# A change to a kernel

A Trainium2 kernel in raw Bass. Each change is traced through the code before it is run; then its result is given, and at the end why.

## The inputs

The reference program's inputs, by name, type and shape:

~~~text
x: float32 [2, 512, 512]
ctx_512: float32 [2, 1024, 128]
L0_xattn_Wq: float32 [2048, 512]
L0_xattn_w_kc_q: float32 [16, 128, 384]
L0_xattn_w_kc_kv: float32 [16, 128, 128]
L0_xattn_W_qr: float32 [16, 384, 64]
L0_xattn_W_kr: float32 [16, 128, 64]
L0_xattn_Wo: float32 [512, 2048]
L0_ffn_gate_w: float32 [2048, 512]
L0_ffn_gate_b: float32 [2048]
L0_ffn_val_w: float32 [2048, 512]
L0_ffn_val_b: float32 [2048]
L0_ffn_out_w: float32 [512, 2048]
L0_ffn_out_b: float32 [512]
~~~

## The kernel

This version passes the check below. Parts that the changes do not touch are left out, as marked.

~~~python
from contextlib import ExitStack
import numpy as np
import concourse.bass as bass
from concourse import mybir
ALU = mybir.AluOpType
ACT = mybir.ActivationFunctionType
AX = mybir.AxisListType.X
F32 = mybir.dt.float32
F32R = mybir.dt.float32r
BF16 = mybir.dt.bfloat16
P = 128
B, S, L = 2, 512, 1024
D = 512
H, K, DC, DQ, R = 16, 128, 128, 384, 64
HID = 2048
KD = D // P
CQ = DQ // P
U = S // P
# ... lines 19 to 24 stand in the diff
    return ("part", k, n, group)
SCORE = ("S",)
A0, A1, V1, V0, C0, C1 = ("A", 0, "next"), ("A", 1, "next"), ("V", 1, "last"), ("V", 0), ("C", 0, "next"), ("C", 1, "next")
STEPS = (
    (SCORE, part(0, 2, A0), ("T", 7, 0, "last"), part(1, 2, A0), ("T", 7, 1, "last")),
    (SCORE, ("K", 1, 0), part(0, 4, V1), ("B", 0, 0, "next"), part(1, 4, V1), ("B", 0, 1, "next"),
# ... lines 31 to 43 left out
SPLIT_KINDS = "ACKMVT"
LONG_KINDS = "ACV"
RING = 3
class Head:
    def __init__(self, number, i=None):
        self.number, self.i = number, i
    def after(self, per_head, count):
        fixed = self.number * per_head + count
        return fixed if self.i is None else self.i * (2 * per_head) + fixed
    def plus(self, n):
        return Head(self.number + n, self.i)
# ... lines 55 to 60 left out
def steps_of(first=False, last=False):
# ... lines 62 to 70 left out
def count(groups, kinds):
    return sum(g[0] in kinds for g in groups)
# ... lines 73 to 78 left out
    def __init__(self, head, kind="middle"):
        self.head, self.kind = head, kind
        self.first, self.last = kind == "first", kind == "last"
# ... lines 82 to 107 left out
        at, bank = self.order.index(group), self.bank[group]
# ... lines 109 to 112 left out
        order = [g for g, _ in self.before]
        mine = group[:-1] if self.first else group
        return order.index(mine) + 1 - len(order)
WQ, WC, WRK, WVO = range(4)
LOTS = (D, DQ, CQ * R + R, D + DC)
# ... lines 118 to 122 left out
        last = nc.vector.bn_aggr(mv[:, u, :], stats[:, u, :])
# ... lines 124 to 131 left out
def attention_setup(nc, x_in, ctx_in, cos_k, sin_k, cos_q, sin_q, t):
    with ExitStack() as ctx:
        sb = lambda name, shape, dt=F32: ctx.enter_context(nc.sbuf_tensor(name, shape, dt))
        sem = lambda name: ctx.enter_context(nc.semaphore(name))
        normed = sb("normed", [P, NU, D])
# ... lines 137 to 142 left out
        mv = sb("mv", [P, NU, 2])
        root = sb("root", [P, NU])
        var_eps = sb("var_eps", [P, NU])
        rstd = sb("rstd", [P, NU])
        tmp = sb("tmp", [P, NU])
# ... lines 148 to 151 left out
        chain, normed_ready = sem("chain"), sem("normed_ready")
# ... lines 153 to 161 left out
        with nc.Block() as block:
            @block.sync
            def _(sp):
                sp.dma_start(kv[:], ctx_in.rearrange("b (c p) d -> p (b c) d", p=P)).then_inc(kv_loaded, 16)
                sp.dma_start(tab_cos[:], cos_k).then_inc(tables, 16)
                sp.dma_start(tab_sin[:], sin_k).then_inc(tables, 16)
                sp.dma_start(t["cos"][:], cos_q).then_inc(q_tables, 16)
                sp.dma_start(t["sin"][:], sin_q).then_inc(q_tables, 16)
                sp.wait_ge(q_tables, 32)
            @block.gpsimd
            def _(pool):
# ... lines 173 to 179 left out
                half = DC // 2
# ... lines 181 to 198 left out
            def _(act):
                x_tiles = x_in.rearrange("b (u p) d -> p (b u) d", p=P)
                for q in range(4):
                    act.dma_start(t["acc"][:, 2 * q:2 * q + 2, :], x_tiles[:, 2 * q:2 * q + 2, :]).then_inc(x_loaded, 16)
                act.wait_ge(var_ready, 1)
                nc.scalar.activation(root[:], var_eps[:], ACT.Sqrt).then_inc(root_ready, 1)
                for n in range(TILES):
                    act.wait_ge(turned_full, n + 1)
                    out = x_slot(t["x_hi"], n) if n < NU else k_slot(t["kt_hi"], n - NU)
                    nc.scalar.copy(out, tile_of(turned, n)).then_inc(turned_hi, 1)
            @block.vector
            def _(dve):
                links = [0]
                def link(ins):
                    links[0] += 1
                    ins.then_inc(chain, 1)
                    dve.wait_ge(chain, links[0])
# ... lines 216 to 219 left out
                for u in range(NU):
                    nc.vector.tensor_scalar(normed[:, u, :], t["acc"][:, u, :], mv[:, u, 0:1], rstd[:, u:u + 1],
                                            ALU.subtract, ALU.mult).then_inc(normed_ready, 1)
                for n in range(TILES):
                    dve.wait_ge(turned_hi, n + 1)
                    hi, out = ((x_slot(t["x_hi"], n), x_slot(t["x_lo"], n)) if n < NU else
                               (k_slot(t["kt_hi"], n - NU), k_slot(t["kt_lo"], n - NU)))
                    nc.vector.tensor_tensor(out, tile_of(turned, n), hi.bitcast(F32), ALU.subtract).then_inc(turned_lo, 1)
            @block.tensor
            def _(pe):
                pe.wait_ge(ident_ready, 2)
                for n in range(TILES):
                    if n < NU:
                        pe.wait_ge(normed_ready, n + 1)
                    else:
                        pe.wait_ge(kv_rotated, (n - NU) // (TILES // 2 - NU // 2) + 1)
                    if n >= 6:
                        pe.wait_ge(turned_lo, n - 5)
                    for c in range(4):
                        src = (normed[:, n, c * P:(c + 1) * P] if n < NU else
# ... lines 240 to 261 stand in the diff
        pt = [sb(f"pt_{x}", [P, LC, S], F32R) for x in ("hi", "lo")]
        cv = [sb(f"cv_{x}", [P, S], F32R) for x in ("hi", "lo")]
        neg_max, sums, inv = sb("neg_max", [P, NU]), sb("sums", [P, NU]), sb("inv", [P, NU])
        scores = ps("scores", [P, 2, L])
        banks = ps("banks", [P, RING + 1, 512])
        loaded = sem("loaded")
        split_hi = sem("split_hi")
        wq_ready, wc_ready, wr_ready, wk_ready = sem("wq_ready"), sem("wc_ready"), sem("wr_ready"), sem("wk_ready")
        wv_ready, wo_ready = sem("wv_ready"), sem("wo_ready")
        rot_sum, rot_hi, rot_ready = sem("rot_sum"), sem("rot_hi"), sem("rot_ready")
# ... lines 272 to 283 stand in the diff
            if group[-1] == "next":
                return p.head.plus(1), group[:-1]
            if group[-1] == "last":
                return p.head.plus(-1), group[:-1]
            return p.head, group
        def turned_at(group):
            _, u, half = group
# ... lines 291 to 299 stand in the diff
                        sp.wait_ge(wo_ready, h.after(1, 0))
                elif lot == WC:
                    sp.wait_ge(wq_ready, h.after(1, 1))
                elif lot == WRK:
                    sp.wait_ge(wc_ready, h.after(1, 1))
                else:
                    sp.wait_ge(wk_ready, h.after(1, 1))
                src = pack[bass.ds(h.after(4, lot), 1), :, 0:LOTS[lot]].rearrange("o p n -> (o p) n")
                sp.dma_start(load[:, 0:LOTS[lot]], src).then_inc(loaded, 16)
            def prepare(p):
                for lot in (WQ, WC, WRK, WVO):
                    load_lot(p.head, lot)
# ... lines 312 to 325 stand in the diff
                if h.i is not None:
                    apart()
                nc.gpsimd.tensor_scalar(dst[0], src, 1.0, 0.0, ALU.mult, ALU.add).then_inc(split_hi, 1)
                pool.wait_ge(split_hi, h.after(6, nth + 1))
                return nc.gpsimd.tensor_tensor(dst[1], src, dst[0].bitcast(F32), ALU.subtract)
            def lot_loaded(h, lot):
                pool.wait_ge(loaded, h.after(64, 16 * (lot + 1)))
            def split_wq(h):
                lot_loaded(h, WQ)
                split(h, 0, [w[:].rearrange("p c k -> p (c k)") for w in wq], load[:, 0:D]).then_inc(wq_ready, 1)
            def split_wc(h):
                lot_loaded(h, WC)
                split(h, 1, [w[:] for w in wc], load[:, 0:DQ]).then_inc(wc_ready, 1)
# ... lines 339 to 349 left out
            def rotate(h, b, c, rot_free):
                n = 3 * b + c
                total, hi, lo = rot_cos[:, c, :], rot[0][:, c, :], rot[1][:, c, :]
                nc.gpsimd.tensor_tensor(total, total, rot_sin[:, c, :], ALU.add).then_inc(rot_sum, 1)
# ... lines 354 to 358 left out
                nc.gpsimd.tensor_scalar(hi, total, 1.0, 0.0, ALU.mult, ALU.add).then_inc(rot_hi, 1)
                pool.wait_ge(rot_hi, h.after(6, n + 1))
                nc.gpsimd.tensor_tensor(lo, total, hi.bitcast(F32), ALU.subtract).then_inc(rot_ready, 1)
            def prepare(p):
                split_wq(p.head)
                split_wc(p.head)
                split_wr_wk(p.head)
                split_wv_wo(p.head)
                for b in range(B):
                    for c in range(CQ):
                        pool.wait_ge(group_read, p.full(("B", b, max(c, 1))))
                        rotate(p.head, b, c, p.full(("C", 0)) if b else None)
# ... lines 371 to 378 stand in the diff
                    rotate(nxt, 0, c, None)
                pool.wait_ge(group_full, p.full(("K", 1, 1)))
                split_wr_wk(nxt)
                pool.wait_ge(group_full, p.full(("M",)))
                split_wv_wo(nxt)
                for c in range(CQ):
                    pool.wait_ge(group_read, p.full(("B", 1, max(c, 1), "next")))
# ... lines 386 to 394 stand in the diff
                kind, src = group[0], banks[:, p.bank[marked], :]
                if kind == "A":
                    out = q[0][:]
                elif kind == "C":
                    out = qr[:, group[1], :]
                elif kind == "K":
                    out = kr[0][:, group[1], group[2] * 512:(group[2] + 1) * 512]
                elif kind == "M":
                    out = m[0][:]
                elif kind == "V":
                    out = cv[0][:]
                else:
                    out, src = pt[0][turned_at(group)], rows3(src)
                nc.scalar.copy(out, src).then_inc(group_hi, 1)
            def exponentials(p, u):
                act.wait_ge(max_ready, p.head.after(NU, u + 1))
                if u >= 2:
                    act.wait_ge(group_full, p.full(("T", u - 2, 1)))
                elif not p.first:
                    act.wait_ge(group_full, p.read(p.earlier(("T", 6, 1))) if u == 0 else p.full(("T", 7, 1, "last")))
                nc.scalar.activation(probs[:, u % 2, :], scores[:, u % 2, :], ACT.Exp, bias=neg_max[:, u:u + 1],
                                     accum_out=sums[:, u:u + 1]).then_inc(exp_ready, 1)
            def outside(p):
                for g in p.order:
                    if g[0] in SPLIT_KINDS:
                        high_part(p, g)
            def period(p):
                for u, step in enumerate(p.steps):
                    for item in step:
                        if item == SCORE:
# ... lines 425 to 433 stand in the diff
                src = banks[:, bank, :]
                if kind in SPLIT_KINDS:
                    dve.wait_ge(group_hi, p.hi(marked))
                    if kind == "C":
                        low = qr[R:2 * R, group[1], :]
                        return nc.vector.tensor_tensor(low, banks[R:2 * R, bank, :], low.bitcast(F32), ALU.subtract)
# ... lines 440 to 447 left out
                    else:
                        pair, src = [x[turned_at(group)] for x in pt], rows3(src)
                    return nc.vector.tensor_tensor(pair[1], src, pair[0].bitcast(F32), ALU.subtract)
                if kind == "B":
                    _, b, c = group
# ... lines 453 to 456 left out
                    nc.vector.tensor_tensor(rot_cos[:, c, :], src, t["cos"][:, c, :], ALU.mult)
                    if c < 2:
                        return nc.vector.tensor_tensor(rot_sin[:, 1 - c, :], src, t["sin"][:, c, :], ALU.mult)
                    nc.vector.tensor_tensor(rot_sin[0:64, c, :], banks[64:128, bank, :], t["sin"][64:128, c, :], ALU.mult)
                    return nc.vector.tensor_tensor(rot_sin[64:128, c, :], banks[0:64, bank, :], t["sin"][0:64, c, :], ALU.mult)
                _, b, j = group
                if j == 0:
                    dve.wait_ge(exp_ready, h.after(NU, U * (b + 1)))
                    nc.vector.reciprocal(inv[:, U * b:U * (b + 1)], sums[:, U * b:U * (b + 1)]).then_inc(inv_ready, 1)
# ... lines 466 to 468 left out
                return nc.vector.scalar_tensor_tensor(out=t["acc"][:, u, :], in0=src, scalar=inv[:, u:u + 1],
                                                      in1=t["acc"][:, u, :], op0=ALU.mult, op1=ALU.add)
            def row_max(h, u):
                dve.wait_ge(scores_full, h.after(NU, u + 1))
                nc.vector.tensor_reduce(neg_max[:, u:u + 1], scores[:, u % 2, :], AX, ALU.max,
                                        negate=True).then_inc(max_ready, 1)
            def outside(p):
                for g in p.order:
                    take_out(p, g).then_inc(group_read, 1)
            def period(p):
                for u, step in enumerate(p.steps):
                    for item in step:
                        if item == SCORE:
                            row_max(p.head, u)
# ... lines 483 to 490 stand in the diff
                return mm
            def products(p, marked, k=0, parts=1):
                h, group = owner(p, marked)
                kind, out = group[0], banks[:, p.bank[marked], :]
                mark = marked[len(group):]
                free = p.bank_free(marked)
# ... lines 497 to 537 left out
                else:
                    _, u, half = group
# ... lines 540 to 542 left out
                        mm = nc.tensor.transpose(out[:, c * P:(c + 1) * P], probs[:, u % 2, at:at + P], t["ident"][:])
                if k == parts - 1:
                    mm.then_inc(group_full, 1)
            def score_tile(p, u):
# ... lines 547 to 551 left out
                else:
                    pe.wait_ge(group_read, p.read(p.earlier(("K", 0, 1, "next")), p.earlier(C0)))
# ... lines 554 to 560 left out
            def outside(p):
                for g in p.order:
                    products(p, g)
            def period(p):
                for u, step in enumerate(p.steps):
                    for item in step:
                        if item == SCORE:
                            score_tile(p, u)
                        elif item[0] == "part":
                            products(p, item[3], item[1], item[2])
# ... lines 571 to 670 stand in the diff
                    if u >= 2:
                        pe.wait_ge(xt_ready, u - 1)
                    for c in range(KD):
# ... lines 674 to 684 stand in the diff
                def link(ins):
# ... lines 686 to 744 stand in the diff
        sem = lambda name: ctx.enter_context(nc.semaphore(name))
        NH = HID // 512
        NP = 2 * NH
        HC = HID // P
        gate, val, sigma = sb("gate", [P, HID]), sb("val", [P, HID]), sb("sigma", [P, HID])
# ... lines 750 to 756 left out
        gv_full, gv_read = sem("gv_full"), sem("gv_read")
        silu_ready, hidden_ready, h_range = sem("silu_ready"), sem("hidden_ready"), sem("h_range")
        h_lifted, h_rounded = sem("h_lifted"), sem("h_rounded")
        ht_full, ht_ready, out_full, out_done, stored = sem("ht_full"), sem("ht_ready"), sem("out_full"), sem("out_done"), sem("stored")
# ... lines 761 to 763 left out
        def run(engine, tile, after):
            tile(Head(0), 0)
            tile(Head(1), 1)
            with engine.Fori(0, (NU - 2) // 2) as i:
                for odd in range(2):
                    tile(Head(2 + odd, i), 2)
            after(Head(NU - 2), Head(NU - 1))
        def acc(u):
# ... lines 772 to 776 left out
        block = ctx.enter_context(nc.Block())
        @block.tensor
        def _(pe):
# ... lines 780 to 790 left out
                    mm = nc.tensor.transpose(ps_h[:, c * P:(c + 1) * P], h_quant[:, c * P:(c + 1) * P], t["ident_b"][:])
# ... lines 792 to 804 left out
            def after(h6, h7):
                for h in (h6, h7):
                    turn(h)
                    contract(h)
            run(pe, tile, after)
        @block.vector
        def _(dve):
            def scale(h, n, before):
                dst, b, sc = ((gate, t["gate_b"], t["x_gate"]), (val, t["val_b"], t["x_val"]))[n % 2]
# ... lines 814 to 819 left out
            def range_of(h):
                one = slice(h.number % 2, h.number % 2 + 1)
# ... lines 822 to 827 left out
                nc.vector.tensor_scalar(h_out[:, one], h_gamma[:, one], t["gamma"][:, 2:3], None, ALU.mult)
                nc.vector.reciprocal(h_scale[:, one], h_gamma[:, one]).then_inc(h_range, 1)
            def round_down(h):
                dve.wait_ge(h_lifted, h.after(1, 1))
                nc.vector.tensor_scalar(h_quant[:], hidden[:, h.number % 2, :], MAGIC + 127, MAGIC, ALU.min,
                                        ALU.subtract).then_inc(h_rounded, 1)
# ... lines 834 to 837 left out
            def finish(h):
                one = slice(h.number % 2, h.number % 2 + 1)
                dve.wait_ge(out_full, h.after(1, 1))
                tile = acc(h.after(1, 0))
                nc.vector.scalar_tensor_tensor(out=tile, in0=ps_o[:], scalar=h_out[:, one],
                                               in1=tile, op0=ALU.mult, op1=ALU.add).then_inc(out_done, 1)
# ... lines 844 to 854 left out
            def after(h6, h7):
                copy_ht(h6)
                range_of(h7)
                finish(h6)
                round_down(h7)
                copy_ht(h7)
                finish(h7)
            run(dve, tile, after)
        @block.scalar
        def _(act):
            def silu(h, n, before):
                act.wait_ge(gv_read, h.after(NP, 2 * n + 1))
                nc.scalar.activation(sigma[:, part_of(n)], gate[:, part_of(n)], ACT.Silu).then_inc(silu_ready, 1)
            def lift(h):
                s = h.number % 2
                act.wait_ge(h_range, h.after(3, 3))
                nc.scalar.activation(hidden[:, s, :], hidden[:, s, :], ACT.Identity, bias=t["magic"][:],
                                     scale=h_scale[:, s:s + 1]).then_inc(h_lifted, 1)
            def tile(h, before):
                for n in range(NH):
                    silu(h, n, before)
                    if before and n == 1:
                        lift(h.plus(-1))
            run(act, tile, lambda h6, h7: lift(h7))
        @block.gpsimd
        def _(pool):
            def tile(h, before):
                for n in range(NH):
                    pool.wait_ge(silu_ready, h.after(NH, n + 1))
                    pool.wait_ge(gv_read, h.after(NP, 2 * n + 2))
                    if before == 2 and n == 0:
                        pool.wait_ge(h_rounded, h.after(1, -1))
                    nc.gpsimd.tensor_tensor(hidden[:, h.number % 2, part_of(n)], sigma[:, part_of(n)],
                                            val[:, part_of(n)], ALU.mult).then_inc(hidden_ready, 1)
            run(pool, tile, lambda h6, h7: None)
        @block.sync
        def _(sp):
            def tile(h, before):
                if before == 2:
                    store(h.plus(-2))
            def store(h):
                sp.wait_ge(out_done, h.after(1, 1))
                dst = out_tiles[bass.ds(h.after(1, 0), 1), :, :].rearrange("o p d -> (o p) d")
                sp.dma_start(dst, acc(h.after(1, 0))).then_inc(stored, 16)
            def after(h6, h7):
                store(h6)
                store(h7)
                sp.wait_ge(stored, 16 * NU)
            run(sp, tile, after)
def xattn_ffn(nc, x, ctx_in, pack, gate_w, val_w, out_w, gate_b, val_b, out_b,
              cos_q, sin_q, cos_k, sin_k, out):
# ... lines 906 to 929 stand in the diff
    f = np.arange(length, dtype=np.float32)[:, None] * inv[None, :]
    sin, cos = (np.repeat(g(f), 2, axis=-1).astype(np.float32) for g in (np.sin, np.cos))
    signed = np.concatenate([-sin[:, :dim // 2], sin[:, dim // 2:]], axis=-1)
    return cos, signed
ORDER = np.concatenate([np.arange(0, 128), np.arange(192, 320), np.arange(128, 192), np.arange(320, 384)])
def kernel(**inputs):
# ... lines 936 to 938 left out
    wq = w["L0_xattn_Wq"].reshape(H, K, KD, P).transpose(0, 3, 2, 1).reshape(H, P, D)
    wo = w["L0_xattn_Wo"].reshape(D, H, K).transpose(1, 2, 0)
    wc = w["L0_xattn_w_kc_q"][:, :, ORDER]
    wr = w["L0_xattn_W_qr"][:, ORDER, :].reshape(H, CQ, P, R).transpose(0, 2, 1, 3).reshape(H, P, CQ * R)
    wrk = np.concatenate([wr, w["L0_xattn_W_kr"]], axis=2)
    wvo = np.concatenate([wo, w["L0_xattn_w_kc_kv"]], axis=2)
    pack = np.zeros((H + 1, 4, P, max(LOTS)), np.float32)
    for lot, a in enumerate((wq, wc, wrk, wvo)):
# ... lines 947 to 969 left out
~~~

## The check

Each version is built for the chip and then run in the instruction-level simulator with its race detector on. The run must end, and the outputs must be finite and agree with the reference within bounds. A version can fail by a data race, a semaphore race, a deadlock, NaN or inf, wrong values, a read of memory that it has not written, or a refusal by the build. The simulator fills memory that was never written with NaN and refuses most reads of bytes that still belong to an earlier tile. The race detector takes semaphore waits and drains, with what follows from them, as order. Queue order serves between TensorE's matmuls and transposes, except in the row-tile case below; on another engine it does not order a compute instruction's write after an earlier compute instruction's read, whatever the distance. It also counts as data races, when nothing orders them, two engines on one PSUM bank and 32-partition quadrant, reads included; two matmuls from different row tiles of one tiling mode into one bank and quadrant; and two Pool instructions in which different Q7 cores both read or both write the same 16 partitions, the cores being counted from each operand's start partition. A wait on an engine's compute instruction covers its earlier compute instructions. Most reads of SBUF or PSUM bytes last written under another tensor's name are refused, padding included.

## Change 1, to the kernel above

~~~diff
--- before.py
+++ after.py
@@ -19,6 +19,10 @@
 NU = B * U
 LC = L // P
 NK = B * LC
+RAW_PARTS = 4
+RAW_LOTS = 3 * RAW_PARTS
+RAW_WIDTH = HID * KD // RAW_PARTS
+RAW_EARLY = 10
 EPS = 1e-5
 MAGIC = 1.5 * 2.0 ** 23
 def part(k, n, group):
@@ -240,22 +244,27 @@
                                kv_cos[:, (n - NU) * 4 + c, :])
                         mm = nc.tensor.transpose(turned[:, n % 6, c * P:(c + 1) * P], src, t["ident"][:])
                     mm.then_inc(turned_full, 1)
-def attention_heads(nc, pack, t):
+def raw_lot(sources, n):
+    src = sources[n // RAW_PARTS]
+    k = src.shape[1] // RAW_PARTS
+    return src[:, n % RAW_PARTS * k:(n % RAW_PARTS + 1) * k, :]
+def attention_heads(nc, pack, sources, t, early, raw):
     with ExitStack() as ctx:
         sb = lambda name, shape, dt=F32: ctx.enter_context(nc.sbuf_tensor(name, shape, dt))
         sem = lambda name: ctx.enter_context(nc.semaphore(name))
         ps = lambda name, shape: ctx.enter_context(nc.psum_tensor(name, shape, F32))
-        load = sb("load", [P, max(LOTS)])
-        wq = [sb(f"wq_{x}", [P, KD, K], F32R) for x in ("hi", "lo")]
-        wc = [sb(f"wc_{x}", [P, DQ], F32R) for x in ("hi", "lo")]
-        wr = [sb(f"wr_{x}", [P, CQ, 2, R], F32R) for x in ("hi", "lo")]
+        sbe = lambda name, shape, dt=F32: early.enter_context(nc.sbuf_tensor(name, shape, dt, side="right"))
+        load = sbe("load", [P, max(LOTS)])
+        wq = [sbe(f"wq_{x}", [P, KD, K], F32R) for x in ("hi", "lo")]
+        wc = [sbe(f"wc_{x}", [P, DQ], F32R) for x in ("hi", "lo")]
+        wr = [sbe(f"wr_{x}", [P, CQ, 2, R], F32R) for x in ("hi", "lo")]
         wk = [sb(f"wk_{x}", [P, 1, 2, R], F32R) for x in ("hi", "lo")]
         wv = [sb(f"wv_{x}", [P, DC], F32R) for x in ("hi", "lo")]
         wo = [sb(f"wo_{x}", [P, D], F32R) for x in ("hi", "lo")]
         m = [sb(f"m_{x}", [P, D], F32R) for x in ("hi", "lo")]
-        q = [sb(f"q_{x}", [P, S], F32R) for x in ("hi", "lo")]
-        rot_cos, rot_sin = sb("rot_cos", [P, CQ, S]), sb("rot_sin", [P, CQ, S])
-        rot = [sb(f"rot_{x}", [P, CQ, S], F32R) for x in ("hi", "lo")]
+        q = [sbe(f"q_{x}", [P, S], F32R) for x in ("hi", "lo")]
+        rot_cos, rot_sin = sbe("rot_cos", [P, CQ, S]), sbe("rot_sin", [P, CQ, S])
+        rot = [sbe(f"rot_{x}", [P, CQ, S], F32R) for x in ("hi", "lo")]
         qr = sb("qr", [P, B, S], F32R)
         kr = [sb(f"kr_{x}", [P, B, L], F32R) for x in ("hi", "lo")]
         probs = sb("probs", [P, 2, L])
@@ -272,12 +281,15 @@
         group_full, group_hi, group_read = sem("group_full"), sem("group_hi"), sem("group_read")
         scores_full, max_ready, exp_ready = sem("scores_full"), sem("max_ready"), sem("exp_ready")
         inv_ready = sem("inv_ready")
-        def run(engine, prepare, period, finish):
+        raw_loaded = [sem(f"raw_loaded{n}") for n in range(RAW_EARLY)]
+        summed = sem("summed")
+        def most_heads(engine, prepare, period, finish):
             prepare(Period(Head(0), "prepare"))
             period(Period(Head(0), "first"))
             with engine.Fori(0, (H - 2) // 2) as i:
                 for odd in range(2):
                     period(Period(Head(1 + odd, i)))
+        def last_head(engine, prepare, period, finish):
             period(Period(Head(H - 1), "last"))
             finish(Period(Head(H - 1), "finish"))
         def owner(p, group):
@@ -291,9 +303,7 @@
             return (slice(None), slice(4 * half, 4 * half + 4), slice(u % U * P, (u % U + 1) * P))
         def rows3(x):
             return x.rearrange("p (c s) -> p c s", c=4)
-        block = ctx.enter_context(nc.Block())
-        @block.sync
-        def _(sp):
+        def sync_heads(sp):
             def load_lot(h, lot):
                 if lot == WQ:
                     if h.i is not None or h.number:
@@ -312,14 +322,12 @@
                 for lot in (WQ, WC, WRK):
                     load_lot(p.head.plus(1), lot)
             def period(p):
-                if p.last:
-                    return
                 load_lot(p.head.plus(1), WVO)
                 for lot in (WQ, WC, WRK):
                     load_lot(p.head.plus(2), lot)
-            run(sp, prepare, period, lambda p: sp.wait_ge(loaded, p.head.after(64, 16 * (4 + 3))))
-        @block.gpsimd
-        def _(pool):
+            most_heads(sp, prepare, period, None)
+            sp.wait_ge(loaded, Head(H - 1).after(64, 16 * (4 + 3)))
+        def gpsimd_heads(pool):
             def apart():
                 pool.nop(nofuse=True)
             def split(h, nth, dst, src):
@@ -371,8 +379,6 @@
                 split_wq(p.head.plus(1))
                 split_wc(p.head.plus(1))
             def period(p):
-                if p.last:
-                    return
                 nxt = p.head.plus(1)
                 for c in range(CQ):
                     pool.wait_ge(group_read, p.full(("B", 0, max(c, 1), "next")))
@@ -386,9 +392,8 @@
                     rotate(nxt, 1, c, p.full(C0))
                 split_wq(p.head.plus(2))
                 split_wc(p.head.plus(2))
-            run(pool, prepare, period, lambda p: None)
-        @block.scalar
-        def _(act):
+            most_heads(pool, prepare, period, None)
+        def scalar_heads(act, run):
             def high_part(p, marked):
                 act.wait_ge(group_full, p.full(marked))
                 _, group = owner(p, marked)
@@ -425,9 +430,23 @@
                             exponentials(p, u)
                         elif done_by(item) and done_by(item)[0] in SPLIT_KINDS:
                             high_part(p, done_by(item))
-            run(act, outside, period, outside)
-        @block.vector
-        def _(dve):
+                    if p.last and u:
+                        add_up(u - 1)
+            def finish(p):
+                for g in p.order:
+                    if g[0] == "V":
+                        for n in range(U * B - 1, RAW_EARLY):
+                            add_up(n)
+                    if g[0] in SPLIT_KINDS:
+                        high_part(p, g)
+            def add_up(n):
+                act.wait_ge(raw_loaded[n], 16)
+                if n:
+                    act.wait_ge(summed, n)
+                nc.scalar.activation(t["scratch"][:], t["raw_early"][:, n, :], ACT.Abs,
+                                     accum_out=t["partial"][:, n:n + 1]).then_inc(summed, 1)
+            run(act, outside, period, finish)
+        def vector_heads(dve, run):
             def take_out(p, marked):
                 h, group = owner(p, marked)
                 bank, kind = p.bank[marked], group[0]
@@ -483,8 +502,7 @@
                         elif done_by(item):
                             take_out(p, done_by(item)).then_inc(group_read, 1)
             run(dve, outside, period, outside)
-        @block.tensor
-        def _(pe):
+        def tensor_heads(pe, run):
             def three(out, ws, xs, first=True, last=True):
                 for n, (a, c) in enumerate(((0, 0), (0, 1), (1, 0))):
                     mm = nc.tensor.matmul(out, ws[a], xs[c], start=first and n == 0, stop=last and n == 2)
@@ -571,100 +589,147 @@
                         else:
                             products(p, item)
             run(pe, outside, period, outside)
-def ffn_weights(nc, gate_w, val_w, out_w, gate_b, val_b, out_b, t):
+        with nc.Block() as block:
+            @block.sync
+            def _(sp):
+                sync_heads(sp)
+            @block.gpsimd
+            def _(pool):
+                gpsimd_heads(pool)
+            @block.scalar
+            def _(act):
+                scalar_heads(act, most_heads)
+            @block.vector
+            def _(dve):
+                vector_heads(dve, most_heads)
+            @block.tensor
+            def _(pe):
+                tensor_heads(pe, most_heads)
+        early.close()
+        t["raw_early"] = raw.enter_context(nc.sbuf_tensor("raw_early", [P, RAW_EARLY, RAW_WIDTH], F32, side="right"))
+        t["scratch"] = sb("scratch", [P, RAW_WIDTH], BF16)
+        with nc.Block() as block:
+            @block.sync
+            def _(sp):
+                for n in range(RAW_EARLY):
+                    src = raw_lot(sources, n)
+                    dst = t["raw_early"][:, n, :].rearrange("p (c n) -> p c n", c=src.shape[1])
+                    sp.dma_start(dst, src).then_inc(raw_loaded[n], 16)
+            @block.scalar
+            def _(act):
+                scalar_heads(act, last_head)
+            @block.vector
+            def _(dve):
+                vector_heads(dve, last_head)
+            @block.tensor
+            def _(pe):
+                tensor_heads(pe, last_head)
+def ffn_weights(nc, sources, gate_b, val_b, out_b, t):
     with ExitStack() as ctx:
         sb = lambda name, shape, dt=F32: ctx.enter_context(nc.sbuf_tensor(name, shape, dt))
         sem = lambda name: ctx.enter_context(nc.semaphore(name))
-        PARTS, WIDTH = 4, HID * KD // 4
-        LOTS_ALL = 3 * PARTS
-        adds = ["scalar" if n % 3 else "vector" for n in range(LOTS_ALL)]
-        rounds = [("scalar", "vector", "gpsimd", "scalar")[n % PARTS] for n in range(LOTS_ALL)]
-        raw = sb("raw", [P, LOTS_ALL, WIDTH])
-        scratch = sb("scratch", [P, 2, WIDTH], BF16)
-        partial, partial3 = sb("partial", [P, LOTS_ALL]), sb("partial3", [P, 3])
+        by_pool = (3, 7, 9)
+        by_act = [n for n in range(RAW_LOTS) if n not in by_pool]
+        late = range(RAW_EARLY, RAW_LOTS)
+        LO, HI = 0, NU // 2
+        raw_late = sb("raw_late", [P, len(late), RAW_WIDTH])
+        partial3, inv_gamma = sb("partial3", [P, 3]), sb("inv_gamma", [P, 3])
         ones, minus_magic = sb("ones", [P, P]), sb("minus_magic", [P, 1])
-        inv_gamma = sb("inv_gamma", [P, 3])
         stats, root, mv = sb("stats2", [P, NU, 6]), sb("root2", [P, NU]), sb("mv2", [P, NU, 2])
-        var_eps, tmp, rstd = sb("var_eps2", [P, NU]), sb("tmp2", [P, NU]), sb("rstd2", [P, NU])
-        normed = sb("normed2", [P, 2, D])
+        var_eps, tmp, rstd, shift = (sb(n, [P, NU]) for n in ("var_eps2", "tmp2", "rstd2", "shift"))
+        normed = sb("normed2", [P, NU, D])
         quant = sb("quant", [P, 2, D], BF16)
         x_max, x_scale = sb("x_max", [P, NU]), sb("x_scale", [P, NU])
         total = ctx.enter_context(nc.psum_tensor("total", [P, 3], F32))
         ps_x = ctx.enter_context(nc.psum_tensor("ps_x", [P, 2, 1024], BF16))
-        loaded = [sem(f"raw_loaded{n}") for n in range(LOTS_ALL)]
+        loaded = [sem(f"late_loaded{n}") for n in late]
         biases, ones_ready, total_ready, chain = sem("biases"), sem("ones_ready"), sem("total_ready"), sem("chain2")
-        summed_act, summed_dve, partial_ready = sem("summed_act"), sem("summed_dve"), sem("partial_ready")
-        gamma_ready, lifted, clipped, ternary = sem("gamma_ready"), sem("lifted"), sem("clipped"), sem("ternary_ready")
-        own_act, own_pool = sem("own_act"), sem("own_pool")
+        late_sum_act, late_sum_dve, partial_ready, gamma_ready = sem("late_sum_act"), sem("late_sum_dve"), sem("partial_ready"), sem("gamma_ready")
+        lifted, dropped, ternary = sem("lifted"), sem("dropped"), sem("ternary_ready")
+        pool_lifted, pool_clipped = sem("pool_lifted"), sem("pool_clipped")
         stats_seen, var_ready, root_ready = sem("stats_seen2"), sem("var_ready2"), sem("root_ready2")
+        shift_ready, normed_ready, scale_ready, x_lifted = sem("shift_ready"), sem("normed_ready2"), sem("scale_ready"), sem("x_lifted")
         quant_ready, xt_full, xt_ready, ident_b, biased = sem("quant_ready"), sem("xt_full"), sem("xt_ready"), sem("ident_b"), sem("biased")
-        normed_all = sem("normed_all")
-        sources = [w.rearrange("(c p) n -> p c n", p=P) for w in (gate_w, val_w, out_w)]
-        def lots(who):
-            return [n for n in range(LOTS_ALL) if rounds[n] == who]
+        def lot(n):
+            return raw_late[:, n - RAW_EARLY, :] if n in late else t["raw_early"][:, n, :]
         def ternary_lot(n):
-            return t["ternary"][:, n // PARTS, n % PARTS * WIDTH:(n % PARTS + 1) * WIDTH]
+            return t["ternary"][:, n // RAW_PARTS, n % RAW_PARTS * RAW_WIDTH:(n % RAW_PARTS + 1) * RAW_WIDTH]
         with nc.Block() as block:
             @block.sync
             def _(sp):
-                for n in range(LOTS_ALL):
-                    src = sources[n // PARTS]
-                    k = src.shape[1] // PARTS
-                    dst = raw[:, n, :].rearrange("p (c n) -> p c n", c=k)
-                    sp.dma_start(dst, src[:, n % PARTS * k:(n % PARTS + 1) * k, :]).then_inc(loaded[n], 16)
+                for k, n in enumerate(late):
+                    src = raw_lot(sources, n)
+                    sp.dma_start(lot(n).rearrange("p (c n) -> p c n", c=src.shape[1]), src).then_inc(loaded[k], 16)
                 sp.dma_start(t["out_b"][:], out_b.partition_broadcast(P)).then_inc(biases, 16)
                 sp.dma_start(t["gate_b"][:], gate_b.partition_broadcast(P)).then_inc(biases, 16)
                 sp.dma_start(t["val_b"][:], val_b.partition_broadcast(P)).then_inc(biases, 16)
             @block.gpsimd
             def _(pool):
+                nc.gpsimd.memset(ones[:], 1.0)
                 nc.gpsimd.memset(t["magic"][:], MAGIC)
-                nc.gpsimd.memset(minus_magic[:], -MAGIC)
-                nc.gpsimd.memset(ones[:], 1.0).then_inc(ones_ready, 1)
+                nc.gpsimd.memset(minus_magic[:], -MAGIC).then_inc(ones_ready, 1)
                 nc.gpsimd.tensor_copy(t["ident_b"][:], t["ident"][:]).then_inc(ident_b, 1)
+                def lift_and_clip(k, n):
+                    w = n // RAW_PARTS
+                    pool.wait_ge(gamma_ready, w + 1)
+                    nc.gpsimd.tensor_scalar(lot(n), lot(n), inv_gamma[:, w:w + 1], MAGIC, ALU.mult,
+                                            ALU.add).then_inc(pool_lifted, 1)
+                    pool.wait_ge(pool_lifted, k + 1)
+                    nc.gpsimd.tensor_scalar(lot(n), lot(n), MAGIC + 1, MAGIC - 1, ALU.min,
+                                            ALU.max).then_inc(pool_clipped, 1)
+                for k, n in enumerate(by_pool):
+                    lift_and_clip(k, n)
                 pool.wait_ge(biases, 48)
-                pool.wait_ge(normed_all, 1)
+                pool.wait_ge(normed_ready, NU)
                 for u in range(NU):
                     nc.gpsimd.tensor_tensor(t["acc"][:, u, :], t["acc"][:, u, :], t["out_b"][:], ALU.add).then_inc(biased, 1)
-                for k, n in enumerate(lots("gpsimd")):
-                    w = n // PARTS
-                    pool.wait_ge(gamma_ready, w + 1)
-                    pool.wait_ge(loaded[n], 16)
-                    lot = raw[:, n, :]
-                    nc.gpsimd.tensor_scalar(lot, lot, inv_gamma[:, w:w + 1], MAGIC, ALU.mult, ALU.add).then_inc(own_pool, 1)
-                    pool.wait_ge(own_pool, 2 * k + 1)
-                    nc.gpsimd.tensor_scalar(lot, lot, MAGIC + 1, MAGIC - 1, ALU.min, ALU.max).then_inc(own_pool, 1)
-                    pool.wait_ge(own_pool, 2 * k + 2)
-                    nc.gpsimd.tensor_scalar(ternary_lot(n), lot, -MAGIC, 1.0, ALU.add, ALU.mult).then_inc(ternary, 1)
                 pool.wait_ge(biased, NU)
             @block.scalar
             def _(act):
+                def lift(n):
+                    w = n // RAW_PARTS
+                    act.wait_ge(gamma_ready, w + 1)
+                    nc.scalar.activation(lot(n), lot(n), ACT.Identity, bias=t["magic"][:],
+                                         scale=inv_gamma[:, w:w + 1]).then_inc(lifted, 1)
+                def drop(k):
+                    act.wait_ge(pool_clipped, k + 1)
+                    nc.scalar.activation(ternary_lot(by_pool[k]), lot(by_pool[k]), ACT.Identity,
+                                         bias=minus_magic[:]).then_inc(ternary, 1)
+                def lift_tokens(first):
+                    act.wait_ge(scale_ready, 1 if first == LO else 2)
+                    for u in range(first, first + NU // 2):
+                        nc.scalar.activation(normed[:, u, :], normed[:, u, :], ACT.Identity, bias=t["magic"][:],
+                                             scale=x_scale[:, u:u + 1]).then_inc(x_lifted, 1)
+                act.wait_ge(ones_ready, 1)
+                lift(by_act[0])
                 act.wait_ge(var_ready, 1)
                 nc.scalar.activation(root[:], var_eps[:], ACT.Sqrt).then_inc(root_ready, 1)
-                mine = [n for n in range(LOTS_ALL) if adds[n] == "scalar"]
-                for k, n in enumerate(mine):
-                    act.wait_ge(loaded[n], 16)
-                    if k >= 2:
-                        act.wait_ge(summed_act, k - 1)
-                    nc.scalar.activation(scratch[:, k % 2, :], raw[:, n, :], ACT.Abs,
-                                         accum_out=partial[:, n:n + 1]).then_inc(summed_act, 1)
-                def lift(n):
-                    w = n // PARTS
-                    act.wait_ge(gamma_ready, w + 1)
-                    nc.scalar.activation(raw[:, n, :], raw[:, n, :], ACT.Identity, bias=t["magic"][:],
-                                         scale=inv_gamma[:, w:w + 1]).then_inc(lifted, 1)
-                def drop(k, n):
-                    act.wait_ge(clipped, k + 1)
-                    nc.scalar.activation(ternary_lot(n), raw[:, n, :], ACT.Identity,
-                                         bias=minus_magic[:]).then_inc(ternary, 1)
-                act.wait_ge(ones_ready, 1)
-                own = lots("scalar")
-                lift(own[0])
-                for k, n in enumerate(own):
-                    if k + 1 < len(own):
-                        lift(own[k + 1])
-                    drop(k, n)
+                lift(by_act[1])
+                act.wait_ge(shift_ready, 1)
+                for u in range(NU):
+                    nc.scalar.activation(normed[:, u, :], t["acc"][:, u, :], ACT.Identity, bias=shift[:, u:u + 1],
+                                         scale=rstd[:, u:u + 1]).then_inc(normed_ready, 1)
+                lift_tokens(LO)
+                lift_tokens(HI)
+                act.wait_ge(loaded[0], 16)
+                nc.scalar.activation(ternary_lot(late[0]), lot(late[0]), ACT.Abs,
+                                     accum_out=t["partial"][:, late[0]:late[0] + 1]).then_inc(late_sum_act, 1)
+                drop(0)
+                for n in by_act[2:6]:
+                    lift(n)
+                drop(1)
+                for n in by_act[6:]:
+                    lift(n)
+                drop(2)
             @block.tensor
             def _(pe):
+                def total_of(w):
+                    pe.wait_ge(partial_ready, w + 1)
+                    nc.tensor.matmul(total[:, w:w + 1], ones[:], partial3[:, w:w + 1], start=True,
+                                     stop=True).then_inc(total_ready, 1)
+                pe.wait_ge(ones_ready, 1)
+                total_of(0)
+                total_of(1)
                 pe.wait_ge(ident_b, 1)
                 for u in range(NU):
                     pe.wait_ge(quant_ready, u + 1)
@@ -674,11 +739,7 @@
                         mm = nc.tensor.transpose(ps_x[:, u % 2, c * P:(c + 1) * P], quant[:, u % 2, c * P:(c + 1) * P],
                                                  t["ident_b"][:])
                     mm.then_inc(xt_full, 1)
-                pe.wait_ge(ones_ready, 1)
-                for w in range(3):
-                    pe.wait_ge(partial_ready, w + 1)
-                    nc.tensor.matmul(total[:, w:w + 1], ones[:], partial3[:, w:w + 1], start=True,
-                                     stop=True).then_inc(total_ready, 1)
+                total_of(2)
             @block.vector
             def _(dve):
                 links = [0]
@@ -686,59 +747,71 @@
                     links[0] += 1
                     ins.then_inc(chain, 1)
                     dve.wait_ge(chain, links[0])
+                def add_up(w):
+                    nc.vector.tensor_reduce(partial3[:, w:w + 1], t["partial"][:, w * RAW_PARTS:(w + 1) * RAW_PARTS], AX,
+                                            ALU.add).then_inc(partial_ready, 1)
+                def mean_of(w):
+                    dve.wait_ge(total_ready, max(w + 1, 2))
+                    one = slice(w, w + 1)
+                    link(nc.vector.tensor_scalar(t["gamma"][:, one], total[:, one], 1.0 / (D * HID), 1e-5, ALU.mult, ALU.max))
+                    nc.vector.reciprocal(inv_gamma[:, one], t["gamma"][:, one]).then_inc(gamma_ready, 1)
+                rounded = [0]
+                def round_down(n):
+                    rounded[0] += 1
+                    dve.wait_ge(lifted, rounded[0])
+                    nc.vector.tensor_scalar(ternary_lot(n), lot(n), MAGIC + 1, MAGIC, ALU.min,
+                                            ALU.subtract).then_inc(dropped, 1)
+                    dve.wait_ge(dropped, rounded[0])
+                    nc.vector.tensor_scalar(ternary_lot(n), ternary_lot(n), -1.0, None, ALU.max).then_inc(ternary, 1)
+                def ranges(first):
+                    for u in range(first, first + NU // 2):
+                        dve.wait_ge(normed_ready, u + 1)
+                        ins = nc.vector.tensor_reduce(x_max[:, u:u + 1], normed[:, u, :], AX, ALU.max,
+                                                      apply_absolute_value=True)
+                    link(ins)
+                    half = slice(first, first + NU // 2)
+                    link(nc.vector.tensor_scalar(t["x_gamma"][:, half], x_max[:, half], 1e-5, 1.0 / 127.0, ALU.max, ALU.mult))
+                    nc.vector.reciprocal(x_scale[:, half], t["x_gamma"][:, half]).then_inc(scale_ready, 1)
                 def copy_xt(u):
                     dve.wait_ge(xt_full, u + 1)
-                    nc.vector.tensor_copy(t["xt"][:, :, u * P:(u + 1) * P],
-                                          ps_x[:, u % 2, 0:D].rearrange("p (c s) -> p c s", c=KD)).then_inc(xt_ready, 1)
+                    nc.vector.tensor_scalar(t["xt"][:, :, u * P:(u + 1) * P],
+                                            ps_x[:, u % 2, 0:D].rearrange("p (c s) -> p c s", c=KD), -128.0, None,
+                                            ALU.max).then_inc(xt_ready, 1)
+                add_up(0)
+                add_up(1)
+                mean_of(0)
+                mean_of(1)
                 link(statistics(nc, dve, t["acc"], stats, mv, stats_seen))
                 nc.vector.tensor_scalar(var_eps[:], mv[:, :, 1], EPS, None, ALU.add).then_inc(var_ready, 1)
                 inverse_deviation(nc, dve, var_eps[:], root[:], rstd[:], tmp[:], root_ready, link)
+                link(nc.vector.tensor_tensor(tmp[:], mv[:, :, 0], rstd[:], ALU.mult))
+                nc.vector.tensor_scalar(shift[:], tmp[:], -1.0, None, ALU.mult).then_inc(shift_ready, 1)
+                round_down(by_act[0])
+                round_down(by_act[1])
+                ranges(LO)
+                ranges(HI)
+                dve.wait_ge(loaded[1], 16)
+                nc.vector.tensor_reduce(t["partial"][:, late[1]:late[1] + 1], lot(late[1]), AX, ALU.add,
+                                        apply_absolute_value=True).then_inc(late_sum_dve, 1)
                 for u in range(NU):
-                    x, one = normed[:, u % 2, :], slice(u, u + 1)
-                    link(nc.vector.tensor_scalar(x, t["acc"][:, u, :], mv[:, u, 0:1], rstd[:, one], ALU.subtract, ALU.mult))
-                    link(nc.vector.tensor_reduce(x_max[:, one], x, AX, ALU.max, apply_absolute_value=True))
-                    link(nc.vector.tensor_scalar(t["x_gamma"][:, one], x_max[:, one], 1e-5, 1.0 / 127.0, ALU.max, ALU.mult))
-                    link(nc.vector.reciprocal(x_scale[:, one], t["x_gamma"][:, one]))
-                    link(nc.vector.tensor_scalar(x, x, x_scale[:, one], MAGIC, ALU.mult, ALU.add))
-                    link(nc.vector.tensor_scalar(x, x, MAGIC + 127, MAGIC - 128, ALU.min, ALU.max))
+                    dve.wait_ge(x_lifted, u + 1)
                     if u >= 2:
                         dve.wait_ge(xt_full, u - 1)
-                    nc.vector.tensor_scalar(quant[:, u % 2, :], x, MAGIC, None, ALU.subtract).then_inc(quant_ready, 1)
+                    nc.vector.tensor_scalar(quant[:, u % 2, :], normed[:, u, :], MAGIC + 127, MAGIC, ALU.min,
+                                            ALU.subtract).then_inc(quant_ready, 1)
                     if u:
                         copy_xt(u - 1)
-                nc.vector.tensor_copy(tmp[:], rstd[:]).then_inc(normed_all, 1)
                 copy_xt(NU - 1)
-                taken = 0
-                for w in range(3):
-                    one = slice(w, w + 1)
-                    here = range(w * PARTS, (w + 1) * PARTS)
-                    for n in here:
-                        if adds[n] == "vector":
-                            dve.wait_ge(loaded[n], 16)
-                            nc.vector.tensor_reduce(partial[:, n:n + 1], raw[:, n, :], AX, ALU.add,
-                                                    apply_absolute_value=True).then_inc(summed_dve, 1)
-                    dve.wait_ge(summed_dve, adds[:(w + 1) * PARTS].count("vector"))
-                    dve.wait_ge(summed_act, adds[:(w + 1) * PARTS].count("scalar"))
-                    nc.vector.tensor_reduce(partial3[:, one], partial[:, w * PARTS:(w + 1) * PARTS], AX,
-                                            ALU.add).then_inc(partial_ready, 1)
-                    dve.wait_ge(total_ready, w + 1)
-                    link(nc.vector.tensor_scalar(t["gamma"][:, one], total[:, one], 1.0 / (D * HID), 1e-5, ALU.mult, ALU.max))
-                    nc.vector.reciprocal(inv_gamma[:, one], t["gamma"][:, one]).then_inc(gamma_ready, 1)
+                dve.wait_ge(late_sum_act, 1)
+                dve.wait_ge(late_sum_dve, 1)
+                add_up(2)
+                mean_of(2)
+                dve.wait_ge(scale_ready, 2)
                 for w, name in enumerate(("x_gate", "x_val")):
                     nc.vector.tensor_scalar(t[name][:], t["x_gamma"][:], t["gamma"][:, w:w + 1], None, ALU.mult)
-                dve.wait_ge(gamma_ready, 3)
-                clips = 0
-                for n in range(LOTS_ALL):
-                    lot, w = raw[:, n, :], n // PARTS
-                    if rounds[n] == "scalar":
-                        dve.wait_ge(lifted, clips + 1)
-                        nc.vector.tensor_scalar(lot, lot, MAGIC + 1, MAGIC - 1, ALU.min, ALU.max).then_inc(clipped, 1)
-                        clips += 1
-                    elif rounds[n] == "vector":
-                        link(nc.vector.tensor_scalar(lot, lot, inv_gamma[:, w:w + 1], MAGIC, ALU.mult, ALU.add))
-                        link(nc.vector.tensor_scalar(lot, lot, MAGIC + 1, MAGIC - 1, ALU.min, ALU.max))
-                        nc.vector.tensor_scalar(ternary_lot(n), lot, MAGIC, None, ALU.subtract).then_inc(ternary, 1)
-                dve.wait_ge(ternary, LOTS_ALL)
+                for n in by_act[2:]:
+                    round_down(n)
+                dve.wait_ge(ternary, RAW_LOTS)
 def ffn(nc, out, t):
     with ExitStack() as ctx:
         sb = lambda name, shape, dt=F32: ctx.enter_context(nc.sbuf_tensor(name, shape, dt))
@@ -906,24 +979,28 @@
     with ExitStack() as ctx:
         def sb(name, shape, dt=F32):
             return ctx.enter_context(nc.sbuf_tensor(name, shape, dt))
-        t = {"acc": sb("acc", [P, NU, D]), "ident": sb("ident", [P, P])}
-        with ExitStack() as heads:
-            def sbh(name, shape, dt=F32):
-                return heads.enter_context(nc.sbuf_tensor(name, shape, dt))
-            for x_or_k, shape in (("x", [P, KD, B * S]), ("kt", [P, B * L]), ("v", [P, NK, DC])):
-                for part in ("hi", "lo"):
-                    t[f"{x_or_k}_{part}"] = sbh(f"{x_or_k}_{part}", shape, F32R)
-            t["cos"], t["sin"] = sbh("cos", [P, CQ, S]), sbh("sin", [P, CQ, S])
+        t = {"acc": sb("acc", [P, NU, D]), "ident": sb("ident", [P, P]), "partial": sb("partial", [P, RAW_LOTS])}
+        sources = [w.rearrange("(c p) n -> p c n", p=P) for w in (gate_w, val_w, out_w)]
+        raw = ctx.enter_context(ExitStack())
+        with ExitStack() as heads, ExitStack() as early:
+            for name, shape in (("kt", [P, B * L]), ("v", [P, NK, DC])):
+                for half in ("hi", "lo"):
+                    t[f"{name}_{half}"] = heads.enter_context(nc.sbuf_tensor(f"{name}_{half}", shape, F32R))
+            for half in ("hi", "lo"):
+                t[f"x_{half}"] = early.enter_context(nc.sbuf_tensor(f"x_{half}", [P, KD, B * S], F32R, side="right"))
+            for name in ("cos", "sin"):
+                t[name] = early.enter_context(nc.sbuf_tensor(name, [P, CQ, S], F32, side="right"))
             attention_setup(nc, x, ctx_in, cos_k, sin_k, cos_q, sin_q, t)
-            attention_heads(nc, pack, t)
-        t["ternary"] = sb("ternary", [P, 3, 8192], BF16)
-        t["ident_b"] = sb("ident_b16", [P, P], BF16)
-        t["gate_b"], t["val_b"], t["out_b"] = sb("gate_bias", [P, HID]), sb("val_bias", [P, HID]), sb("out_bias", [P, D])
-        t["gamma"], t["x_gamma"] = sb("gamma", [P, 3]), sb("x_gamma", [P, NU])
-        t["x_gate"], t["x_val"] = sb("x_gate", [P, NU]), sb("x_val", [P, NU])
-        t["xt"] = sb("xt", [P, KD, B * S], BF16)
-        t["magic"] = sb("magic", [P, 1])
-        ffn_weights(nc, gate_w, val_w, out_w, gate_b, val_b, out_b, t)
+            attention_heads(nc, pack, sources, t, early, raw)
+        with raw:
+            t["ternary"] = sb("ternary", [P, 3, RAW_PARTS * RAW_WIDTH], BF16)
+            t["ident_b"] = sb("ident_b16", [P, P], BF16)
+            t["gate_b"], t["val_b"], t["out_b"] = sb("gate_bias", [P, HID]), sb("val_bias", [P, HID]), sb("out_bias", [P, D])
+            t["gamma"], t["x_gamma"] = sb("gamma", [P, 3]), sb("x_gamma", [P, NU])
+            t["x_gate"], t["x_val"] = sb("x_gate", [P, NU]), sb("x_val", [P, NU])
+            t["xt"] = sb("xt", [P, KD, B * S], BF16)
+            t["magic"] = sb("magic", [P, 1])
+            ffn_weights(nc, sources, gate_b, val_b, out_b, t)
         ffn(nc, out, t)
 def rotary_tables(length, dim):
     inv = np.float32(1.0) / np.float32(10000.0) ** (np.arange(0, dim, 2, dtype=np.float32) / np.float32(dim))
~~~

### Trace

1. The hunks, in order.
- Constants: `RAW_PARTS` 4, `RAW_LOTS` 12, `RAW_WIDTH` 2048, `RAW_EARLY` 10.
- `raw_lot` is added; `load`, `wq`, `wc`, `wr`, `q`, `rot*` move to the right-side stack `early`.
- New semaphores `raw_loaded[0..9]`, `summed`; `run` splits into `most_heads` and `last_head`.
- Sync and Pool lose their last period; sync ends on `loaded`.
- ScalarE gains `add_up(n)`: reads `raw_early`, writes `scratch` and `partial`.
- Two blocks; between them `early.close()`, then `raw_early` [P,10,2048] fp32 and `scratch` bf16.
- `ffn_weights` is redistributed: `raw_late`, `shift`, `normed` of 8 tiles, new semaphores, PSUM `total` and `ps_x`.
- `xattn_ffn`: `partial` long-lived, `x_*`, `cos`, `sin` on the right, `with raw:`.

2. Sync and Pool counts. Sync loads 4+3 lots in prepare and 4 in each of 15 periods: 67 lots, 1072. The wait is 15·64+112 = 1072, which agrees. The removed `if p.last: return` did nothing that the split loses.

3. Does the last head read a freed tensor? `early` totals, in KiB: x 32, cos and sin 12, load 2.5, wq 4, wc 3, wr 3, q 4, rot_cos and rot_sin 12, rot 12, together 84.5; `raw_early` takes 80 of it. Groups A, B and C use these tensors and are marked "next". `steps_of` is left out, so their absence from the last period cannot be read. `kt`, `v`, `wk`, `wv`, `wo`, `qr`, `kr` stay on the left.

4. Space. Last head, left side in KiB: acc 16, ident 0.5, kt 16, v 16, wk 1, wv 1, wo 4, m 4, qr 4, kr 16, probs 8, pt 32, cv 4, scratch 4 = 126.5; with 80 on the right, 206.5. In bytes: 129,536 + 81,920 = 211,456, plus `partial` 48 and three 32-byte tiles, about 211,600 against about 212,800. It fits by about 1,200 bytes. In `ffn_weights`: 16.5 + ternary 48 + biases 18 + xt 8 + raw 80+16 + normed 16 + quant 2 + ones 0.5 + ident_b 0.25 = 205.25 KiB = 210,176 bytes, plus under 1,000 of small tiles. That fits too.

5. `add_up` on ScalarE. The last period calls n = 0..6 for u = 1..7; `finish` calls `range(7, 10)` for each "V" group in `p.order`. Each call waits `raw_loaded[n] >= 16` and `summed >= n`, which orders the rewrites of `scratch`. One V group (V1, "last") gives `summed` = 10. The finish order is left out. `partial[:, 0:10]` is read only in the next block.

6. PSUM `total` is one bank. `total_of(0)` and `total_of(1)` write columns 0 and 1; `mean_of(0)` and `mean_of(1)` wait `total_ready >= max(w+1, 2)` = 2, so no read overlaps either matmul. `total_of(2)` waits `partial_ready >= 3`, raised by `add_up(2)` on DVE, which covers the earlier DVE reads. `mean_of(2)` waits for 3. The bank question closes.

7. Deadlock? ScalarE: `lift(0)` needs gamma 1, which DVE gives before the statistics. Sqrt needs `var_ready`; `lift(1)` precedes `shift_ready`; DVE's `round_down(0)`, `round_down(1)` need lifted 1, 2, both issued before the norms. `ranges` needs `normed_ready`; `lift_tokens` needs `scale_ready` 1, 2. The quant loop needs `x_lifted`. `by_act` = 0,1,2,4,5,6,8,10,11. `lift(8)` needs gamma 3, from `mean_of(2)`, which needs `late_sum_act`, issued earlier on ScalarE. Pool's lot 9 needs gamma 3; `drop(2)` is last. `ternary` reaches 9+3 = 12. No cycle forms.

8. Lot 10. The Abs writes junk into `ternary_lot(10)` and raises `late_sum_act`; DVE waits on it before `add_up(2)` and so before `round_down(10)` rewrites those bytes. `lift(10)` overwrites `lot(10)` after that read on the same engine; it waits gamma 3, which follows `late_sum_act`. Lot 11's DVE read precedes `gamma_ready` 3 on DVE. Both close.

9. `round_down`. The first instruction waits `lifted`, the second `dropped >= rounded`. min(x, MAGIC+1) − MAGIC, then max with −1, equals the old clip. A large negative value rounded in bf16 is still below −1. For `quant`, values lie within ±127 by the scale, are integers, and are exact in bf16; `copy_xt` adds the −128 bound.

10. `tmp`. `tensor_tensor(tmp[:], mv[:, :, 0], rstd[:])` follows `inverse_deviation`, which takes `link` and uses `tmp`. The old code read `rstd` straight after the call, so `rstd`'s write is waited on, and that wait covers earlier DVE reads of `tmp`, provided the write of `rstd` is last; the body is left out. `shift` = −mean·rstd; ScalarE computes acc·rstd + shift in one fma, differing from the old form by rounding only. The wait on `shift_ready` covers `rstd`.

11. `normed`. ScalarE writes tile u; DVE reads after `normed_ready >= u+1`; `lift_tokens` rewrites after `scale_ready`, raised by DVE after those reads, which also follow the first writes. DVE reads again after `x_lifted >= u+1`. `quant[:, u % 2]` is rewritten after `xt_full >= u-1`. In `ranges`, only the last reduce is linked, which covers the four. `x_gate` reads `x_gamma` after `scale_ready >= 2` and `gamma` after its links.

12. Pool. `acc += out_b` waits `normed_ready >= 8`, which follows ScalarE's reads and, through `shift_ready`, the statistics. In `lift_and_clip`, the clip waits `pool_lifted`; the next lift touches another lot, and all operands start at partition 0, so each core keeps its own 16 partitions. `inv_gamma[:, w]` is read after gamma w+1 while other columns are written. `ones_ready` sits on the third memset and covers `ones` and `magic`. `drop` waits `pool_clipped`.

13. Semaphore increments. `ternary` is raised by ScalarE and DVE and waited only at its full 12. Each raw load has its own semaphore. `biases` is waited at 48.

14. Allocation order. `t["ternary"]` and its neighbours enter `ctx` on the left after `heads` closes; `raw` closes on the right after `ffn_weights`, the only right-side tensor then alive. `scratch` closes first on the left. `early` is closed twice, harmless for an ExitStack. Each side frees in stack order. About 36 semaphores are live in either phase; the Trainium skill (Trainium Kernel Development and Optimization) gives 256 per core. Semaphores of `attention_heads` persist over both blocks because `ctx` holds them.

15. Weighing. No printed line yields a fault. The riskiest new access is DVE's read of `total` beside TensorE's second write to that bank, closed by `dve.wait_ge(total_ready, max(w + 1, 2))`. Open points are the thin space margin, the left-out finish order and the last period's use of freed tensors. The forecast is a pass.

Verdict before the run: it passes the check (chance of passing: 66 in 100).

### Result

The version passed the check.

## Why change 1 passed

A near version failed with a data race:

~~~text
PsumBankConflict: PSUM bank conflict (core 0): DVE READ(total) and the earlier PE WRITE(total) both use PSUM bank 0, partitions 0-31, and nothing orders them: the earlier instruction is PE instruction #3938 and engine DVE is only synchronized with PE instructions through #3937.
Prior Instruction I-3697 :  PE Matmult wait:S[partial_ready]>=2 out=[dt.float32@total_set+1:[[3, 128], [1, 1]]] in=[dt.float32@partial3_set+1:[[3, 128], [1, 1]], dt.float32@ones_set:[[128, 128], [1, 128]]] start_tensor_calc=True stop_tensor_calc=True tile_size=(128, 128) tile_position=(0, 0)  update:S[total_ready]++1
[cut]
~~~

From that version to this one:

~~~diff
--- before.py
+++ after.py
@@ -752,5 +752,5 @@
                                             ALU.add).then_inc(partial_ready, 1)
                 def mean_of(w):
-                    dve.wait_ge(total_ready, w + 1)
+                    dve.wait_ge(total_ready, max(w + 1, 2))
                     one = slice(w, w + 1)
                     link(nc.vector.tensor_scalar(t["gamma"][:, one], total[:, one], 1.0 / (D * HID), 1e-5, ALU.mult, ALU.max))
~~~

The most exposed place is the PSUM tensor `total`, [P, 3] fp32, whose three columns lie in one bank. The change moves `total_of(0)` and `total_of(1)` to the head of TensorE's stream, and DVE issues `add_up(0)` and `add_up(1)` before `mean_of(0)`. The old loop issued the next sum only after reading the current column, so `partial_ready` held each matmul behind the earlier read. That protection is gone for columns 0 and 1.

The deciding rule is in the Trainium skill (PSUM — Partial Sum Buffer): two engines may not use one bank and quadrant at once, even on different columns. The check states the same rule, and the message agrees with it.

`dve.wait_ge(total_ready, max(w + 1, 2))` keeps it right: the first read waits for both matmuls. The near version waited `w + 1`, which is 1 for `mean_of(0)`. The message names the unordered write: the Matmult with `wait:S[partial_ready]>=2` into `total_set+1`, which is `total_of(1)`, PE instruction #3938, while DVE was synchronized only through #3937. The reader is likely the `tensor_scalar` of `mean_of(0)`.

`total_of(2)` waits `partial_ready >= 3`, raised by DVE's `add_up(2)` after both reads, and `mean_of(2)` waits for 3. On the chip, the skill page reports a `PSUM_COLLISION` error where such accesses overlap; neither version was run there.

The trace in hindsight. Step 6 decided it, naming the line that the near version lacks, and step 15 ranked it first. Step 14 is false in "About 36 semaphores are live in either phase": `ffn_weights` opens 27 (2 + 4 + 4 + 3 + 2 + 3 + 4 + 5), while `attention_heads` holds 29 from the printed lines; both are far under 256. Steps 3 and 5 rested on the left-out `steps_of` and finish order, and step 10 on the left-out body of `inverse_deviation`. The pass settles these for the simulator: no read of a freed tensor, no race on `scratch` or `tmp`, and the space of step 4 fits the build.

To carry over. When a change lets several matmuls into different columns of one small PSUM tensor issue before the first read, check that the reader's wait counts every matmul into that bank that can be in flight, not only the one that wrote its column.
